# A change to a kernel

A Trainium2 kernel in raw Bass. Each change is traced through the code before it is run; then its result is given, and at the end why.

## The inputs

From the reference program:

~~~python
kernel_name = 'mk_decoder_preln_d1_seqx_r8_2ab441'
~~~

The reference program's inputs, by name, type and shape:

~~~text
x: float32 [4, 256, 128]
ctx_1024: float32 [4, 256, 128]
L0_attn_W_qkv: float32 [3072, 128]
L0_attn_b_qkv: float32 [3072]
L0_attn_W_o: float32 [128, 1024]
L0_attn_b_o: float32 [128]
L0_xattn_Wq: float32 [128, 128]
L0_xattn_bq: float32 [128]
L0_xattn_Wk: float32 [128, 128]
L0_xattn_bk: float32 [128]
L0_xattn_Wv: float32 [128, 128]
L0_xattn_bv: float32 [128]
L0_xattn_Wo: float32 [128, 128]
L0_xattn_bo: float32 [128]
L0_ffn_Wr: float32 [128, 8]
L0_ffn_br: float32 [8]
L0_ffn_W1: float32 [8, 128, 512]
L0_ffn_b1: float32 [8, 512]
L0_ffn_W2: float32 [8, 512, 128]
L0_ffn_b2: float32 [8, 128]
~~~

## The kernel

This version passes the check below. Parts that the changes do not touch are left out, as marked.

~~~python
from contextlib import ExitStack
import concourse.bass as bass
from concourse import mybir
F32 = mybir.dt.float32
F32R = mybir.dt.float32r
BF16 = mybir.dt.bfloat16
U32 = mybir.dt.uint32
ALU = mybir.AluOpType
ACT = mybir.ActivationFunctionType
AX = mybir.AxisListType.X
P = 128
B, S, D = 4, 256, 128
NT = B * S // P
TPB = S // P
H, E1 = 16, 64
HP = H // 2
DH = 8
NE, HID = 8, 512
NC = HID // P
EPS_LN, EPS_RMS = 1e-5, 1.1920929e-07
MASKED = -1.0e38
WARM_UP = 13
PARTS_Q = (0, 0, 0, 1, 1, 2)
PARTS_K = (0, 1, 2, 0, 1, 0)
MAX_ROW = DH * len(PARTS_Q)
LAST = D - 1
LOW = 32
LAST_HALF = NE // 2
DT, ST = TPB, NT - TPB
PAIRS = 2 * ST * P
CAP = 256
SPARE = PAIRS // (CAP + 1)
NS = NE + SPARE
ROW = D + 4
ORDER = tuple(range(NE // 2)) + tuple(j for i in range(SPARE) for j in ((NE + i, NE // 2 + i) if i < NE // 2 else (NE + i,)))
# ... lines 36 to 42 stand in the diff
    if value > 0:
        eng.wait_ge(sem, value)
def decoder_layer(nc, x, ctx_in, w_qkv, b_qkv, w_o, b_o, wq, bq, wk, bk, wv, bv, wo, bo,
                  wr, br, w1, b1, w2, b2, out):
    ctx = ExitStack()
    with ctx:
        def sb(name, shape, dt=F32):
            return ctx.enter_context(nc.sbuf_tensor(name, shape, dt))
        def sem(name):
            return ctx.enter_context(nc.semaphore(name))
        resid = sb("resid", [P, NT, D])
        def overlay(*layouts):
            made = []
            for n, layout in enumerate(layouts):
                kept = ctx if n == len(layouts) - 1 else ExitStack()
                made += [kept.enter_context(nc.sbuf_tensor(name, [P, cols], dt)) for name, cols, dt in layout]
# ... lines 59 to 66 stand in the diff
            [("wk_blk", 2048, F32), ("g_hi", 2048, F32R)], [("ctxT", 1024, F32), ("k_f", 1024, F32)],
            [("ovw", 4096, F32R)], [("q_mem1", 8192, BF16)])
        ovw = ovw[:, :].rearrange("p (r k n) -> p r k n", r=2, k=4)
        hid = [w[:, :].rearrange("p (c n) -> p c n", c=NC) for w in (hid_hi, hid_lo)]
        wk_blk = wk_mem[:, :].rearrange("p (hh n) -> p hh n", n=2 * D)
        q_mem = [q_mem0, q_mem1]
        q_st = [q_mem[b // 2][:, :].rearrange("p (r g n) -> p r g n", r=2, g=HP)[:, b % 2] for b in range(B)]
        px, w2_hi, g_lo, t_hi, t_lo = overlay(
            [("px", 4096, F32), ("w2_hi", 4096, F32R)],
            [("g_lo", 2048, F32R), ("t_hi", 3072, F32R), ("t_lo", 3072, F32R)])
        G = [w[:, :].rearrange("p (h n) -> p h n", n=D) for w in (g_hi, g_lo)]
        t_ring = [w[:, :].rearrange("p (h q) -> p h q", q=S) for w in (t_hi, t_lo)]
        yg = px[:, 0:PAIRS].rearrange("p (n d) -> p n d", d=D)
        px = px[:, :].rearrange("p (r n) -> p r n", r=2)
        wvT, v_sb, w1_hi = overlay([("wvT", 2048, F32R), ("v_sb", 2048, F32)], [("w1_hi", 4096, F32R)])
        wvT = wvT[:, :].rearrange("p (i n) -> p i n", i=2)
        v_sb = v_sb[:, :].rearrange("p (k n) -> p k n", k=2)
        p01, w1_lo, w2_lo, w1_raw, w2_raw = overlay(
            [("p01", H * S + H * P + HP * S, F32)], [("w1_lo", 4096, F32R), ("w2_lo", 4096, F32R)],
            [("w1_raw", 4096, F32), ("w2_raw", 4096, F32)])
        p0 = p01[:, 0:H * S].rearrange("p (h q) -> p h q", h=H)
        p1 = p01[:, H * S:H * S + H * P].rearrange("p (h q) -> p h q", h=H)
        zT = p01[:, H * S + H * P:].rearrange("p (c q) -> p c q", c=HP)
        wq_c = p01[:, 0:1024].rearrange("p (hh d) -> p hh d", d=D)
        wo_nat = p01[:, 6144:7168]
        ctx_nat = p01[:, 7168:8192].rearrange("p (t d) -> p t d", d=D)
        w1_p = [w[:, :].rearrange("p (e n) -> p e n", n=HID) for w in (w1_hi, w1_lo)]
        w2_p = [w[:, :].rearrange("p (n d) -> p n d", d=D) for w in (w2_hi, w2_lo)]
        w1_last = sb("w1_last", [P, LAST_HALF, HID])
        b_nat = sb("b_nat", [P, HP, 3])
        wgtT, yrow, woT = overlay([("wgtT", DT * P, F32R), ("yrow", 2 * CAP, F32)], [("woT", HP * D, F32)])
        yrow = yrow[:, :].rearrange("p (r n) -> p r n", r=2)
        woT = woT[:, :].rearrange("p (c d) -> p c d", d=D)
        n_parts, w1_late, nT, x_f = overlay([("n_parts", 2 * NT * P, F32R)], [("w1_late", LAST_HALF * HID, F32)], [("nT", NT * P, F32), ("x_f", 1024, F32)])
        last_halves = w1_last, w1_late[:, :].rearrange("p (e n) -> p e n", n=HID)
        n_parts = n_parts[:, :].rearrange("p (i n) -> p i n", i=2)
        x_f = x_f[:, :].rearrange("p (r n) -> p r n", r=2)
        negmax = sb("negmax", [P, 2, H])
        psums = sb("psums", [P, 2, H])
        rsum = sb("rsum", [P, 2, H])
        norm = sb("norm", [P, NT, D])
        stats = sb("stats", [P, NT, 6])
        mv = sb("mv", [P, 3, NT, 2])
        rstd = sb("rstd", [P, 3, NT])
        tmp8 = sb("tmp8", [P, 3, NT])
# ... lines 112 to 119 stand in the diff
        v_heads = v_pad[:, :, 0:(DH + 1) * H].rearrange("p t (h d) -> p t h d", d=DH + 1)
        n2T = sb("n2T", [P, S])
        q_f, q_r, q_part, x_lo = overlay([("q_f", S, F32), ("q_r", S, F32), ("q_part", 3 * S, BF16)],
                                         [("x_lo", 1024, F32R)])
        q_part = q_part[:, :].rearrange("p (i n) -> p i n", i=3)
        x_p = [w[:, :].rearrange("p (r n) -> p r n", r=2) for w in (x_hi, x_lo)]
        mneg = sb("mneg", [P, TPB, H])
        m_rest = sb("m_rest", [P, TPB, H])
        m_split = sb("m_split", [P, TPB, 2, 3, HP], BF16)
        m_part = sb("m_part", [3 * H, S], BF16)
        o_raw = sb("o_raw", [P, 4, S])
        k_r = o_raw[:, :, :].rearrange("p a n -> p (a n)")
        yT, y_dense = o_raw[:, 0:2, :], o_raw[:, 2, :]
        r_den = sb("r_den", [P, TPB, 16])
        o_n = sb("o_n", [P, TPB, D])
        oT = sb("oT", [P, S])
        wx = sb("wx", [P, 4, D])
        wqk = sb("wqk", [P, 2, D])
        bqk = sb("bqk", [P, 2])
        brow = sb("brow", [P, 3, D])
        wr_sb = sb("wr_sb", [P, NE])
        wr_last = sb("wr_last", [P, NE])
        b2_sb = sb("b2_sb", [P, D])
        pick_f = sb("pick_f", [P, NE])
        pick = sb("pick", [P, NE, P], F32R)
        ident = sb("ident", [P, P])
        ident_b = sb("ident_b", [P, P], BF16)
        mask = sb("mask", [P, 4, P], BF16)
        half = sb("half", [P, NT])
        score = sb("score", [P, NT, NE])
        top = sb("top", [P, NT, 8])
        top_i = sb("top_i", [P, NT, 8], U32)
        top_f = sb("top_f", [P, NT, 2])
        iota8 = sb("iota8", [P, NE])
        gate = sb("gate", [P, 4, NT])
# ... lines 155 to 157 left out
        xrow = sb("xrow", [P, ST, 2, ROW])
        pad = sb("pad", [P, ROW])
# ... lines 160 to 163 left out
        hots = [sb(f"hot{g}", [P, 2 * (t1 - t0) + 1, NE], BF16) for g, (t0, t1) in enumerate(ROUTED[:2])]
# ... lines 165 to 181 left out
        b2col = sb("b2col", [P, NS])
        xs = nc.dram_tensor("xs", [NS * CAP, ROW], F32, kind="Internal").ap()
        ys = nc.dram_tensor("ys", [PAIRS, D], F32, kind="Internal").ap()
        ps = ctx.enter_context(nc.psum_tensor("ps", [P, 8, 512], F32))
# ... lines 186 to 190 left out
        s_const = sem("s_const")
# ... lines 192 to 194 left out
        s_bias_in, s_wprep, s_q_prep, s_v_prep = sem("s_bias_in"), sem("s_wprep"), sem("s_q_prep"), sem("s_v_prep")
# ... lines 196 to 201 left out
        s_v, s_v_ev = sem("s_v"), sem("s_v_ev")
        s_z, s_z_ev = sem("s_z"), sem("s_z_ev")
        s_mv2, s_n2, s_xb2 = sem("s_mv2"), sem("s_n2"), sem("s_xb2")
        s_misc, s_misc_ev = sem("s_misc"), sem("s_misc_ev")
        s_qpart, s_qfree = sem("s_qpart"), sem("s_qfree")
        s_qst = [sem(f"s_qst{b}") for b in range(B)]
        s_mst = [sem(f"s_mst{b}") for b in range(B)]
        s_mx, s_mx_ev, s_msplit = sem("s_mx"), sem("s_mx_ev"), sem("s_msplit")
        s_st, s_px, s_pv, s_pv_ev = sem("s_st"), sem("s_px"), sem("s_pv"), sem("s_pv_ev")
        s_mv3, s_n3 = sem("s_mv3"), sem("s_n3")
        s_wdiff, s_wr = sem("s_wdiff"), sem("s_wr")
        s_wlast = [sem(f"s_wlast{i}") for i in range(2)]
        s_whi, s_wlo, s_w2hi, s_w2lo = sem("s_whi"), sem("s_wlo"), sem("s_w2hi"), sem("s_w2lo")
        s_pick, s_b2, s_zero = sem("s_pick"), sem("s_b2"), sem("s_zero")
        s_b1 = [sem(f"s_b1{i}") for i in range(2)]
        s_score, s_ed, s_wgt = sem("s_score"), sem("s_ed"), sem("s_wgt")
        s_gt, s_xf, s_xhi, s_xlo = sem("s_gt"), sem("s_xf"), sem("s_xhi"), sem("s_xlo")
        s_h, s_ha, s_hd, s_y = sem("s_h"), sem("s_ha"), sem("s_hd"), sem("s_y")
        s_yT = sem("s_yT")
        s_tab, s_init, s_copied, s_hot, s_pos, s_spare = (
            sem(n) for n in ("s_tab", "s_init", "s_copied", "s_hot", "s_pos", "s_spare"))
        s_xs, s_xr = sem("s_xs"), [sem(f"s_xr{i}") for i in range(3)]
        s_ovw = [sem(f"s_ovw{i}") for i in range(2)]
        s_b2T, s_yev, s_gate = sem("s_b2T"), sem("s_yev"), sem("s_gate")
        s_rank, s_rank_ev = sem("s_rank"), sem("s_rank_ev")
        s_ys = [sem(f"s_ys{i}") for i in range(2)]
        s_yg, s_sum = [sem(f"s_yg{i}") for i in range(B - 1)], sem("s_sum")
# ... lines 229 to 236 stand in the diff
            for (i, s0), ns in ((it, counts), (it2, counts2)):
                for s, n in enumerate(ns, s0):
# ... lines 239 to 244 stand in the diff
            1: [("T", 0, 4)],
            2: [("Z", -1, 2), ("T", 0, 5)],
            3: [("Z", -1, 3)],
            4: [("PJ", -1), ("T", 0, 6), ("T", 0, 7)],
            5: [("V", 0, 0)],
            6: [("n2T", -1), ("V", 0, 1), ("T", 1, 0)],
            7: [("T", 1, 1)],
            8: [("Z", 0, 0), ("T", 1, 2)],
            9: [("q", -1), ("Z", 0, 1)],
            10: [("T", 1, 3)],
        }
        slots = [[("T", 0, 0)], [("T", 0, 1)]]
        for b in range(B):
            at = {s: [(kind, b + db, *n) for kind, db, *n in units if 0 <= b + db < B] for s, units in BESIDE.items()}
            if b == 0:
                at = {s: [k for k in units if k not in (("T", 0, 4), ("T", 0, 5))] for s, units in at.items()}
                for s, u in zip((0, 1, 2, 2), range(2, 6)):
                    at.setdefault(s, []).append(("T", 0, u))
            for s in range(12):
                slot = [("S", b, s)]
                units = sorted(at.get(s, []), key=lambda k: IN_SLOT.index(k[0]))
                if b == 0 and s < 10:
                    units += [("P", 0, s)]
                maxima_now, turn = max_plan.get((b, s), ([], []))
                units = maxima_now[:1] + units + maxima_now[1:] + turn
                slots.append(slot + units)
        last = B - 1
        for b in range(B):
# ... lines 273 to 288 stand in the diff
                if b == 0:
                    slot += tail.get(g, [])
                if g in (2, 4, 6):
                    slot += [("CO", b, g // 2 - 1)]
                if g == 0 and 1 <= b < last:
                    slot += [("CO", b - 1, 3)]
                slot += maxima_now[1:2] + turn + (tail.get(g, []) if b else []) + maxima_now[2:] + more.get((b, g), [])
                slots.append(slot)
        x_units, i = [], 0
        while i < len(SEQ):
            n = 2 if SEQ[i + 1:i + 2] and SEQ[i + 1][0] == SEQ[i][0] else 1
            x_units.append(tuple(range(i, i + n)))
            i += n
        x_of = {i: (x, h) for x, tiles in enumerate(x_units) for h, i in enumerate(tiles)}
        x_kind = [SEQ[tiles[0]][0] for tiles in x_units]
        slots.append([("CO", last, 3), ("oq0", last), ("oT0", last), ("W2", 0, 5), ("oq1", last), ("oT1", last),
                      ("wo", last), ("W2", 0, 6), ("OV", 0), ("WU", 0)])
        beside = {(0, 1, "h"): [("W2", 0, 7)], (2, 0, "h"): [("NT", 2)], (2, 1, "h"): [("RT", 2)],
                  (3, 0, "h"): [("EX", 0)], (3, 1, "h"): [("GS", 0), ("EX", 1)], (4, 0, "h"): [("EX", 2)],
                  (4, 1, "h"): [("GT", 0)], (5, 1, "h"): [("WT", 0), ("GS", 1)]}
        y_done = {}
        for i in range(len(SEQ) + 1):
            slot = [("X", x) for x, tiles in enumerate(x_units) if x == i == 0 or x and tiles[0] == i + 1]
            for u in range(2):
                if i:
                    slot += [("Y", i - 1, u)]
                    kind, j = SEQ[i - 1]
                    if u == 1 and kind == "S":
# ... lines 317 to 319 left out
                slot += beside.get((i, u, "y"), [])
                if i < len(SEQ):
                    slot += [("H", i, u)]
                slot += beside.get((i, u, "h"), [])
            if i == NS + 2:
                slot += [("B2", 0)]
            slots.append(slot)
        slots.append([("YD", 0), ("YO", 0)])
        MISC = ("PJ", "n2T", "q", "mT", "oq0", "oT0", "oq1", "oT1", "wo", "NT", "RT", "WT", "BT", "YT", "YO")
        misc_at = {k: i for i, k in enumerate(k for slot in slots for k in slot if k[0] in MISC)}
        X_BANK, R_BANK = 6, 5
        ring = [k for slot in slots for k in slot if k[0] in "TVZ"]
        ring_bank = {k: 3 + i % 3 for i, k in enumerate(ring)}
        G_BANK, Y_BANK = (0, 1, 2, 7), {"D": 4, "S": 3}
        def score_bank(k):
            return k % 3
        def out_bank(m):
            return 3 + m % 2
        def hidden_bank(n):
            return (5, 1, 2, 0)[n % NC]
        def last_in(bank, users):
            return max((n for n, used in users if used == bank), default=-1)
        score_banks = [score_bank(k) for k in range(2 * HP * B)]
        hidden_banks = [hidden_bank(n) for n in range(2 * len(SEQ))]
        flat = [k for slot in slots for k in slot]
        max_bank, max_before, in_bank = {}, {}, {}
        z_all = flat.index(("Z", B - 1, 3))
        for at, key in enumerate(flat):
# ... lines 348 to 355 stand in the diff
        block = ctx.enter_context(nc.Block())
        def split(eng, step, dst, src, rest, done, before):
            eng.tensor_copy(dst[0], src).then_inc(done, 1)
            eng.wait_ge(done, before + 1)
            step(eng.tensor_tensor(rest, src, dst[0], ALU.subtract))
            eng.tensor_copy(dst[1], rest).then_inc(done, 1)
            eng.wait_ge(done, before + 2)
            eng.tensor_tensor(dst[2], rest, dst[1], ALU.subtract).then_inc(done, 1)
        def split_q(eng, step, b):
            eng.wait_ge(s_misc_ev, misc_at[("q", b)] + 1)
            if b >= 1:
                eng.wait_ge(s_qst[b - 1], 16 * 12)
            split(eng, step, [q_part[:, i, :] for i in range(3)], q_f[:, :], q_r[:, :], s_qpart, 3 * b)
        def load_qkv(eng, i):
            eng.dma_start(w_in[:, 768 * i:768 * (i + 1)].rearrange("p (hh n) -> p hh n", hh=2),
                          w_qkv.rearrange("(hh p c) d -> p hh (c d)", p=P, c=3)[:, 2 * i:2 * i + 2, :]
                          ).then_inc(s_w[i], 16)
        @block.sync
        def _(sp):
            for i in range(2):
                sp.dma_start(resid[:, 4 * i:4 * i + 4, :], x.rearrange(tiles, p=P)[:, 4 * i:4 * i + 4, :]
                             ).then_inc(s_x[i], 16)
            for i in (0, 2):
                load_qkv(sp, i)
            sp.dma_start(wo_nat, w_o).then_inc(s_wo, 16)
            sp.dma_start(ctx_nat, ctx_in.rearrange(tiles, p=P)).then_inc(s_ctx, 16)
            for i, w in enumerate((wq, wk, wv, wo)):
                sp.dma_start(wx[:, i, :], w).then_inc(s_wx, 16)
            with nc.allow_non_contiguous_dma(reason="128 biases, in the order of the permuted columns"):
                for i, v in enumerate((bq, bk)):
                    for par in range(2):
                        sp.dma_start(bqk[64 * par:64 * par + 64, i:i + 1],
                                      v[64 * par:64 * par + 64].rearrange("(g d) -> d g", d=DH)).then_inc(s_ffnb, 16)
            for i, v in enumerate((b_o, bv, bo)):
# ... lines 390 to 395 left out
            for par in range(2):
                for n, part in enumerate(PARTS_K):
                    r = 64 * par + DH * n
                    sp.dma_start(k_st[r:r + DH, :, :], k_part[64 * par:64 * par + 64, part, :]).then_inc(s_kst, 16)
            def stack_q(b):
                sp.wait_ge(s_qpart, 3 * (b + 1))
                sp.wait_ge(s_qfree, b // 2 + 1)
                for par in range(2):
                    for n, part in enumerate(PARTS_Q):
                        r = 64 * par + DH * n
                        sp.dma_start(q_st[b][r:r + DH, :, S * par:S * par + S],
                                     q_part[64 * par:64 * par + 64, part, :]
                                     ).then_inc(s_qst[b], 16)
            def stack_m(b):
                sp.wait_ge(s_misc_ev, misc_at[("mT", b)] + 1)
                for par in range(2):
                    r = 64 * par + MAX_ROW
                    sp.dma_start(q_st[b][r:r + 3, :, S * par:S * par + S], m_part[24 * par:24 * par + 24, :]
# ... lines 414 to 419 left out
            sp.dma_start(xs.rearrange("(n p) d -> p n d", p=P), pad[:, :].unsqueeze(1).to_broadcast([P, 2 * NS, ROW])
# ... lines 421 to 430 left out
            sp.wait_ge(s_misc, misc_at[("PJ", B - 1)] + 1)
# ... lines 432 to 457 left out
            for i, (n0, n1) in enumerate(XR_PARTS):
                sp.dma_start(xr[:, 2 * n0:2 * n1, :], xs.rearrange("(n p) d -> p n d", p=P)[:, 2 * n0:2 * n1, :]
                             ).then_inc(s_xr[i], 16)
            def spare_weights(o):
# ... lines 462 to 464 left out
                for k, w in enumerate((w1_hi, w1_lo, w2_hi, w2_lo)):
# ... lines 466 to 469 left out
            sp.wait_ge(s_st, 2 * HP * B)
# ... lines 471 to 473 left out
            for n in range(2):
                sp.wait_ge(s_ys[n], 32 * len(range(n, NS, 2)))
            for b in range(B - 1):
# ... lines 477 to 479 left out
            for b in range(B - 1):
# ... lines 481 to 484 left out
            sp.dma_start(out.rearrange(tiles, p=P)[:, ST:NT, :], resid[:, ST:NT, :]).then_inc(s_out, 16)
            sp.wait_ge(s_out, 16 * B)
        @block.gpsimd
        def _(pool):
# ... lines 489 to 532 left out
            pool.wait_ge(s_n1, NT)
            pool.wait_ge(s_wx, 112)
            pool.tensor_tensor(resid[:, :, :], resid[:, :, :],
                               brow[:, 0:1, :].to_broadcast([P, NT, D]), ALU.add).then_inc(s_xb, 1)
            pool.wait_ge(s_set_ev, KEYS_OUT)
            split(pool, step, [k_part[:, i, :] for i in range(3)], k_f[:, :], k_r, s_kpart, 0)
            pool.memset(q_mem0[:, :].bitcast(F32), 0.0).then_inc(s_qfree, 1)
# ... lines 540 to 550 left out
            def norm_3(b):
                if b == B - 1:
                    pool.wait_ge(s_misc, misc_at[("n2T", b)] + 1)
                    step(pool.memset(norm[:, ST:NT, LAST:D], 1.0))
# ... lines 555 to 588 left out
            def collect(j):
                pool.wait_ge(s_misc_ev, misc_at[("YT", j)] + 1)
                for h in range(2):
                    pool.indirect_dma_start(ys, bass.IndirectOffsetOnAxis(xr[:, 2 * ORDER[j] + h, D:D + 1].bitcast(U32), 0),
# ... lines 593 to 626 left out
            pool.wait_ge(s_t_lo, HP * B)
# ... lines 628 to 630 left out
            pool.wait_ge(s_misc, misc_at[("PJ", B - 1)] + 1)
# ... lines 632 to 666 left out
            for j in range(NS):
                collect(j)
            for b in range(B - 1):
                add_pairs(b)
        @block.tensor
        def _(pe):
# ... lines 673 to 699 left out
            def ring_free(key):
                k = ring.index(key)
                if k >= 3:
                    kind, b, i = ring[k - 3]
                    if kind == "T":
                        pe.wait_ge(s_t_lo, HP * b + i + 1)
# ... lines 706 to 709 left out
                return ps[:, ring_bank[key], :]
            def n_of(c0, n):
                return [n_parts[:, i, c0:c0 + n] for i in range(2)]
            def t_of(b, u):
                if b == 0:
                    pe.wait_ge(s_set_lo, 2 + u // 2)
                bank = ring_free(("T", b, u))
                for h in (2 * u, 2 * u + 1):
                    last = products(bank[:, S * (h % 2):S * (h % 2) + S], [g[:, h, :] for g in G], n_of(S * b, S))
                last.then_inc(s_t, 1)
            def prepare(n):
                bank = 6 + n % 2
# ... lines 722 to 731 left out
                cols = ps[:, bank, :].rearrange("p (c n) -> p c n", n=P)
# ... lines 733 to 739 left out
                for c in range(4):
# ... lines 741 to 747 left out
                    elif n < 8:
                        if c == 0:
                            last = pe.matmul(ps[:, bank, :], wqk[:, 1, :], ctxT[:, 512 * (n % 2):512 * (n % 2) + 512],
# ... lines 751 to 754 left out
            def scores(b, s):
                k = 12 * b + s
                ge(pe, s_exp, k - 2)
                bank = ps[:, k % 3, :]
                if s % 3 < 2:
                    u = HP * b + 2 * (s // 3) + s % 3
                    pe.wait_ge(s_t_lo, u + 1)
                    for a, t in ((0, 0), (1, 0), (0, 1)):
                        pe.matmul(bank, n_parts[:, a, S * b:S * b + P], t_ring[t][:, 2 * (u % 6):2 * (u % 6) + 2, :],
                                  start=(a + t == 0), stop=False)
                    pe.matmul(bank.rearrange("p (h q) -> p h q", h=2)[:, :, 0:P], ident_b[:, :], mask[:, 0:2, :],
                              start=False, stop=True).then_inc(s_sc, 1)
                else:
                    u = HP * b + 2 * (s // 3)
                    for a, t in ((0, 0), (1, 0), (0, 1)):
                        pe.matmul(bank, n_parts[:, a, S * b + P:S * b + S], t_ring[t][:, 2 * (u % 6):2 * (u % 6) + 4, P:S],
                                  start=(a + t == 0), stop=False)
                    pe.matmul(bank, ident_b[:, :], mask[:, :, :], start=False, stop=True).then_inc(s_sc, 1)
            def values(b, i):
# ... lines 774 to 776 left out
                bank = ring_free(("V", b, i))
                kt, hf = i % 2, i // 2
                products(bank, n_of(S * b + P * kt, P), [wvT[:, j, 512 * hf:512 * hf + 512] for j in range(2)]
                         ).then_inc(s_v, 1)
            def heads_out(b, zu):
                bank = ring_free(("Z", b, zu))
                pe.wait_ge(s_exp, 12 * b + 3 * zu + 3)
                pe.wait_ge(s_v_ev, 4 * b + 2 * (zu // 2) + 2)
                for pair in (2 * zu, 2 * zu + 1):
                    c0 = S * (pair % 2)
                    for kt in range(2):
                        for hp in range(2):
                            h = 2 * pair + hp
                            v = v_sb[:, kt, E1 * h:E1 * h + E1]
                            o = bank[64 * hp:64 * hp + 64, c0:c0 + S]
# ... lines 792 to 796 left out
            def project(b):
                if b == 0:
                    pe.wait_ge(s_set_ev, N1T_OUT + 2)
                misc(("PJ", b))
                pe.wait_ge(s_z_ev, 4 * b + 4)
                for i in range(TPB):
                    for c in range(HP):
                        last = pe.matmul(ps[:, 7, P * i:P * i + P], zT[:, c, P * i:P * i + P], woT[:, c, :],
                                         start=(c == 0), stop=(c == HP - 1))
                last.then_inc(s_misc, 1)
            def misc(key):
                if misc_at[key] == 0:
                    pe.wait_ge(s_vx_ev, 2)
                ge(pe, s_misc_ev, misc_at[key])
            def query(b, n):
                if n == 0:
                    misc(("n2T", b))
                    pe.wait_ge(s_n2, TPB * (b + 1))
                    for i in range(TPB):
                        last = pe.transpose(ps[:, 7, P * i:P * i + P], norm[:, TPB * b + i, :], ident[:, :])
                else:
                    misc(("q", b))
                    last = pe.matmul(ps[:, 7, 0:S], wqk[:, 0, :], n2T[:, :], start=True, stop=True)
                last.then_inc(s_misc, 1)
            def max_scores(b, u):
                g, qt = u // 2, u % 2
                if u == 0:
                    pe.wait_ge(s_qst[b], 16 * 12)
                    if b == 0:
                        pe.wait_ge(s_kst, 16 * 12)
# ... lines 827 to 835 stand in the diff
            def max_turn(b):
                misc(("mT", b))
                pe.wait_ge(s_msplit, b + 1)
                for i in range(TPB):
                    last = pe.matmul(ps[0:3 * H, 7, P * i:P * i + P], m_split[:, i, :, :, :].rearrange("p r n g -> p (r n g)"),
                                     ident_b[:, :], start=True, stop=True)
                last.then_inc(s_misc, 1)
            def cross_scores(b, g, kt):
                if g == 0 and kt == 0:
                    pe.wait_ge(s_mst[b], 16 * 2)
                k = 2 * (HP * b + g) + kt
                if k < 3:
                    pe.wait_ge(s_exp, 12 * B - 2 + k)
                else:
                    pe.wait_ge(s_px, last_in(score_banks[k], enumerate(score_banks[:k])) + 1)
                pe.matmul(ps[:, score_banks[k], :], k_st[:, g, S * b + P * kt:S * b + P * kt + P], q_st[b][:, g, :],
                          start=True, stop=True).then_inc(s_st, 1)
            def cross_out(b, g4):
                pe.wait_ge(s_px, 16 * b + 4 * g4 + 4)
                m = 2 * b + g4 // 2
                if m < 2:
                    pe.wait_ge(s_z_ev, 4 * B)
                else:
                    pe.wait_ge(s_pv_ev, last_in(out_bank(m), ((n, out_bank(n)) for n in range(m))) + 1)
                for kt in range(2):
                    for j in range(4):
                        h = 2 * g4 + j // 2 + 8 * (j % 2)
                        p = px[:, g4 % 2, 1024 * (j // 2) + 512 * kt + S * (j % 2):][:, 0:S]
# ... lines 864 to 866 left out
            def out_step(b, n):
# ... lines 868 to 877 left out
                else:
                    misc(("wo", b))
# ... lines 880 to 883 left out
            def expert_step(kind, n):
                misc((kind, n))
                if kind == "NT":
                    pe.wait_ge(s_n3, ROUTED[n][1])
                    for i, t in enumerate(range(*ROUTED[n])):
                        rows = norm[:, t, :] if t >= ST else xrow[:, t, 0, 0:D]
                        last = pe.transpose(ps[:, 7, P * i:P * i + P], rows, ident[:, :])
                elif kind == "RT":
                    pe.wait_ge(s_pick, 3)
                    for i, t in enumerate(range(*ROUTED[n])):
                        last = pe.matmul(ps[:, 7, NE * i:NE * i + NE], nT[:, P * t:P * t + P], wr_sb[:, :],
                                         start=True, stop=True)
                elif kind == "BT":
                    pe.wait_ge(s_b2, 32)
                    last = pe.transpose(ps[:, 7, 0:P], b2_sb[:, :], ident[:, :])
                elif kind == "WT":
                    pe.wait_ge(s_wgt, 1)
                    for t in range(DT):
                        last = pe.transpose(ps[0:LOW + NE, 7, P * t:P * t + P], wgt_p[:, t, :].bitcast(F32), ident[:, :])
                elif kind == "YT":
                    pe.wait_ge(s_yev, n + 1)
                    for h in range(2):
                        last = pe.transpose(ps[:, 7, P * h:P * h + P], yT[:, n % 2, P * h:P * h + P], ident[:, :])
                else:
                    pe.wait_ge(s_yT, 1)
                    for t in range(DT):
                        last = pe.transpose(ps[:, 7, P * t:P * t + P], y_dense[:, P * t:P * t + P], ident[:, :])
                last.then_inc(s_misc, 1)
            def ranks(g):
# ... lines 913 to 919 stand in the diff
                pe.wait_ge(s_hot, 2 * g + 1)
                count = ps[:, R_BANK, 0:NE * (n + 1)].rearrange("p (j e) -> p j e", e=NE)
                pe.matmul(count, below[:, :], one[:, :, :], start=True, stop=False)
                if g == 1:
                    pe.wait_ge(s_hot, 2)
                    pe.matmul(count, ones[:, :], seen[:, :].unsqueeze(1).to_broadcast([P, n + 1, NE]), start=False, stop=False)
                for j in range(n):
                    last = pe.matmul(count[:, j + 1:n + 1, :], ones[:, :], one[:, j:j + 1, :].to_broadcast([P, n - j, NE]),
                                     start=False, stop=(j == n - 1))
                last.then_inc(s_rank, 1)
            def rows_in(x):
                if x == 0:
                    pe.wait_ge(s_mx_ev, 16 * B)
                elif x_kind[x - 1] == "D":
                    pe.wait_ge(s_xf, x_kind[:x].count("D"))
                else:
                    pe.wait_ge(s_xlo, x)
                if x == x_kind.index("D"):
                    pe.wait_ge(s_misc_ev, misc_at[("WT", 0)] + 1)
                for n, i in enumerate(x_units[x]):
                    kind, j = SEQ[i]
                    if kind == "D":
                        last = pe.matmul(ps[:, X_BANK, CAP * n:CAP * n + CAP], pick[:, j, :], wgtT[:, :], start=True, stop=True)
                    else:
                        j = ORDER[j]
                        pe.wait_ge(s_xr[next(q for q, (n0, n1) in enumerate(XR_PARTS) if j < n1)], 16)
                        for h in range(2):
                            c0 = CAP * n + P * h
                            last = pe.transpose(ps[:, X_BANK, c0:c0 + P], xr[:, 2 * j + h, 0:D], ident[:, :])
                last.then_inc(s_gt, 1)
            def warm():
                pe.wait_ge(s_px, last_in(1, enumerate(score_banks)) + 1)
                for i in range(WARM):
                    pe.matmul(ps[:, 1, :], ident_b[:, :], mask[:, :, :], start=True, stop=True)
            def hidden(i, u):
# ... lines 955 to 958 left out
                bank = hidden_banks[n]
# ... lines 960 to 965 left out
                before = last_in(bank, enumerate(hidden_banks[:n]))
                if before >= 0:
                    pe.wait_ge(s_hd, before + 1)
                elif bank < 3:
                    pe.wait_ge(s_px, last_in(bank, enumerate(score_banks)) + 1)
                else:
                    pe.wait_ge(s_rank_ev, 2)
                for n in range(2):
# ... lines 974 to 978 left out
                    last = products(ps[:, bank, CAP * n:CAP * n + CAP], w,
                                    [part[:, x % 2, CAP * half_x:CAP * half_x + CAP] for part in x_p])
                last.then_inc(s_h, 1)
            def combine(i, u):
                kind, at = SEQ[i]
                j = ORDER[at] if kind == "S" else at
                bank = ps[:, Y_BANK[kind], 0:CAP]
                if u == 0 and (kind == "D" or j < NE):
                    pe.wait_ge(s_w2lo, j + 1)
                if at == 0 and u == 0:
                    pe.wait_ge(s_pv_ev, last_in(Y_BANK[kind], ((m, out_bank(m)) for m in range(2 * B))) + 1)
# ... lines 990 to 994 left out
                for n in range(2):
# ... lines 996 to 1001 left out
                    pe.matmul(bank, w[0], h[0], start=(opens and n == 0), stop=False)
                    pe.matmul(bank, w[1], h[0], start=False, stop=False)
                    last = pe.matmul(bank, w[0], h[1], start=False, stop=(closes and n == 1))
# ... lines 1005 to 1007 left out
            for at, slot in enumerate(slots):
                if at == 2:
                    n_turn(1)
                for kind, b, *i in slot:
# ... lines 1012 to 1025 left out
                    elif kind == "MX":
                        max_scores(b, *i)
                    elif kind == "mT":
# ... lines 1029 to 1031 left out
                    elif kind == "CO":
                        cross_out(b, *i)
                    elif kind in ("oq0", "oT0", "oq1", "oT1", "wo"):
                        out_step(b, ("oq0", "oT0", "oq1", "oT1", "wo").index(kind))
# ... lines 1036 to 1045 left out
                    elif kind == "PS":
                        ranks(b)
                    elif kind in ("NT", "RT", "BT", "WT", "YT", "YO"):
                        expert_step(kind, b)
        @block.scalar
        def _(act):
# ... lines 1052 to 1086 left out
            def t_high(b, u):
                k = HP * b + u
                act.wait_ge(s_t, k + 1)
                if k >= 6:
                    last_use = k - 6
                    act.wait_ge(s_sc, 12 * (last_use // HP) + 3 * (last_use % HP // 2) + 3)
                bank = ps[:, ring_bank[("T", b, u)], :]
                act.copy(t_ring[0][:, 2 * (k % 6):2 * (k % 6) + 2, :], bank.rearrange("p (h q) -> p h q", h=2)
                         ).then_inc(s_t_hi, 1)
            def probabilities(b, u):
                k = 12 * b + u
                act.wait_ge(s_max, k + 1)
                bank = ps[:, k % 3, :]
# ... lines 1100 to 1104 left out
                for i, h in enumerate(heads):
                    dst = p0[:, h, :] if kt == 0 else p1[:, h, :]
                    last = act.activation(dst, bank[:, n * i:n * i + n], ACT.Exp, bias=negmax[:, kt, h:h + 1],
# ... lines 1108 to 1117 left out
            def max_out(b):
                act.wait_ge(s_misc, misc_at[("mT", b)] + 1)
# ... lines 1120 to 1127 left out
            def cross_probabilities(b, g, kt):
                k = 2 * (HP * b + g) + kt
# ... lines 1130 to 1132 left out
                act.activation(px[:, (g // 2) % 2, c0:c0 + 512], ps[:, score_banks[k], :], ACT.Exp,
                               scale=SCALE_X).then_inc(s_px, 1)
            def cross_copy(b, i):
# ... lines 1136 to 1138 left out
                if i == 0:
                    ge(act, s_misc, misc_at[("oq1", b - 1)] + 1 if b else 0)
# ... lines 1141 to 1182 left out
            def expert_copy(kind, n):
# ... lines 1184 to 1187 left out
                elif kind == "NT":
# ... lines 1189 to 1205 left out
            for at, slot in enumerate(slots):
# ... lines 1207 to 1211 left out
                for kind, b, *i in slot:
# ... lines 1213 to 1220 left out
                    elif kind == "mT":
# ... lines 1222 to 1224 left out
                    elif kind == "CO" and i[0] % 2 == 1:
                        cross_copy(b, i[0] // 2)
                    elif kind in ("oT0", "oT1"):
                        out_copy(b, int(kind == "oT1"))
                    elif kind == "WS":
                        weight_high(*i)
                    elif kind == "W2":
# ... lines 1232 to 1236 left out
                    elif kind == "XC":
# ... lines 1238 to 1240 left out
                    elif kind in ("NT", "EX", "BT", "WT", "YD"):
                        expert_copy(kind, b)
        @block.vector
        def _(dve):
# ... lines 1245 to 1285 left out
            def t_low(b, u):
                k = HP * b + u
                dve.wait_ge(s_t_hi, k + 1)
                bank = ps[:, ring_bank[("T", b, u)], :]
                heads = slice(2 * (k % 6), 2 * (k % 6) + 2)
                dve.tensor_tensor(t_ring[1][:, heads, :], bank.rearrange("p (h q) -> p h q", h=2),
# ... lines 1292 to 1341 left out
            def cross_max(b, u):
                g, qt = u // 2, u % 2
                dve.wait_ge(s_mx, 16 * b + u + 1)
                dve.tensor_reduce(mneg[:, qt, :].rearrange("p (r g) -> p r g", r=2)[:, :, g],
                                  ps[:, max_bank[("MX", b, u)], :].rearrange("p (h k) -> p h k", h=2), AX, ALU.max,
                                  negate=True).then_inc(s_mx_ev, 1)
            def split_max(b):
                whole = mneg[:, :, :].rearrange("p t (r g) -> p t r g", r=2)
                rest = m_rest[:, :, :].rearrange("p t (r g) -> p t r g", r=2)
                part = [m_split[:, :, :, i, :] for i in range(3)]
                if b >= 1:
                    dve.wait_ge(s_misc, misc_at[("mT", b - 1)] + 1)
                dve.wait_ge(s_mx_ev, 16 * (b + 1))
                step(dve.tensor_copy(part[0], whole))
                step(dve.tensor_tensor(rest, whole, part[0], ALU.subtract))
                step(dve.tensor_copy(part[1], rest))
                dve.tensor_tensor(part[2], rest, part[1], ALU.subtract).then_inc(s_msplit, 1)
# ... lines 1359 to 1362 left out
            def cross_normalise(b, qt):
# ... lines 1364 to 1366 left out
                for par in range(2):
                    src = turned[:, :, :, :].rearrange("p g (a r) c -> p g a r c", r=2)[:, :, :, par, 0:DH]
                    den = r_den[:, qt, :].rearrange("p (g a r) -> p g a r", g=4, r=2)[:, :, :, par]
                    last = (dve.tensor_tensor(o_n[:, qt, 64 * par:64 * par + 64].rearrange("p (g a d) -> p g a d", g=4, d=DH),
                                           src, den.unsqueeze(3).to_broadcast([P, 4, 2, DH]), ALU.mult))
                last.then_inc(s_misc_ev, 1)
            def cross_residual(b):
                dve.wait_ge(s_misc, misc_at[("wo", b)] + 1)
                dve.wait_ge(s_xb2, b + 1)
                residual(2, b, s_misc_ev, misc_at[("wo", b)] + 1, s_mv3)
            def best_two(n):
                t0, t1 = ROUTED[n]
                ts = slice(t0, t1)
                dve.wait_ge(s_misc, misc_at[("RT", n)] + 1)
                dve.tensor_copy(score[:, ts, :], ps[:, 7, 0:(t1 - t0) * NE].rearrange("p (t e) -> p t e", e=NE)
                                ).then_inc(s_misc_ev, 1)
                dve.wait_ge(s_misc_ev, misc_at[("RT", n)] + 1)
# ... lines 1384 to 1407 left out
            def gates():
                ts = slice(ST, NT)
# ... lines 1410 to 1462 left out
            def spares():
# ... lines 1464 to 1477 left out
                dve.tensor_reduce(b2col[:, NE:NS], spare[:, 1, :, :], AX, ALU.add).then_inc(s_spare, 1)
            def gated(x):
# ... lines 1480 to 1483 left out
                dve.tensor_tensor(x_f[:, n % 2, :].rearrange("p (e q) -> p e q", e=2),
                                  ps[:, X_BANK, :].rearrange("p (e q) -> p e q", e=2),
                                  nT[:, ST * P:NT * P].unsqueeze(1).to_broadcast([P, 2, CAP]), ALU.mult).then_inc(s_xf, 1)
# ... lines 1487 to 1501 left out
            def finish_rows():
                dve.wait_ge(s_misc, misc_at[("YO", 0)] + 1)
                dve.wait_ge(s_n3, NT)
                dve.tensor_tensor(resid[:, ST:NT, :], ps[:, 7, 0:CAP].rearrange("p (t d) -> p t d", d=D),
                                  resid[:, ST:NT, :], ALU.add).then_inc(s_misc_ev, 1)
            pending = []
            for slot in slots[2:]:
                fresh = [k for k in slot if k[0] == "T" or k in (("P", 0, 2), ("P", 0, 3))]
                if slot[0][0] == "S":
                    maxima(*slot[0][1:])
                    pending, fresh = fresh, pending
                else:
                    fresh, pending = pending + fresh, []
                for kind, b, u in fresh:
                    if kind == "T":
                        t_low(b, u)
                    else:
                        prepare_low(u - 2)
                for kind, b, *i in slot:
                    if kind == "V":
                        values_out(b, *i)
                    elif kind == "P" and i[0] >= 8:
                        cross_values(i[0] - 8)
                    elif kind == "PJ":
                        self_residual(b)
                    elif kind == "MX":
                        cross_max(b, *i)
                        if i[0] == 2 * HP - 1:
                            split_max(b)
                    elif kind in ("oq0", "oq1"):
                        cross_normalise(b, int(kind == "oq1"))
                    elif kind == "wo":
                        cross_residual(b)
                    elif kind == "RT":
                        best_two(b)
                    elif kind == "GT":
# ... lines 1538 to 1544 stand in the diff
                    elif kind == "OV":
                        spares()
                    elif kind == "H":
                        relu_low(b, *i)
                    elif kind == "X":
                        if x_kind[b] == "D":
                            gated(b)
                        rows_low(b)
                    elif kind == "YT":
                        rows_out(b)
                    elif kind == "YO":
                        finish_rows()
_INS = ['x', 'ctx_1024', 'L0_attn_W_qkv', 'L0_attn_b_qkv', 'L0_attn_W_o', 'L0_attn_b_o',
        'L0_xattn_Wq', 'L0_xattn_bq', 'L0_xattn_Wk', 'L0_xattn_bk', 'L0_xattn_Wv', 'L0_xattn_bv',
        'L0_xattn_Wo', 'L0_xattn_bo', 'L0_ffn_Wr', 'L0_ffn_br', 'L0_ffn_W1', 'L0_ffn_b1', 'L0_ffn_W2', 'L0_ffn_b2']
def kernel(**inputs):
    import numpy as _np
    import concourse.bacc as _bacc
    from concourse import mybir as _mybir
    from concourse.bass_utils import run_bass_kernel_spmd as _run
    nc = _bacc.Bacc("TRN2", target_bir_lowering=False, num_devices=1)
    arrays, args = {}, []
    for name in _INS:
        a = _np.ascontiguousarray(inputs[name])
        arrays[f"in_{name}"] = a
        args.append(nc.dram_tensor(f"in_{name}", a.shape, _mybir.dt.from_np(a.dtype), kind="ExternalInput").ap())
    shape = arrays["in_x"].shape
    args.append(nc.dram_tensor("out_dram", shape, _mybir.dt.float32, kind="ExternalOutput").ap())
# ... lines 1573 to 1575 left out
~~~

## The check

Each version is built for the chip and then run in the instruction-level simulator with its race detector on. The run must end, and the outputs must be finite and agree with the reference within bounds. A version can fail by a data race, a semaphore race, a deadlock, NaN or inf, wrong values, a read of memory that it has not written, or a refusal by the build. The simulator fills memory that was never written with NaN and refuses most reads of bytes that still belong to an earlier tile.

## Change 1, to the kernel above

~~~diff
--- before.py
+++ after.py
@@ -36,7 +36,7 @@
 SEQ = tuple([("S", j) for j in range(NS)] + [("D", e) for e in range(NE)])
 ROUTED = ((0, 2 * TPB), (2 * TPB, ST), (ST, NT))
 FIRST_OUT = 3
-WARM = 24
+WARM = 8
 TWO_ONES = 1.0 + 0x3F80 / 2.0 ** 23
 SCALE_X = float(DH) ** -0.5
 def ge(eng, sem, value):
@@ -59,8 +59,9 @@
                 if kept is not ctx:
                     kept.close()
             return made
-        w_in, q_mem0, hid_hi, hid_lo = overlay([("w_in", 4096, F32)], [("q_mem0", 8192, BF16)],
-                                               [("hid_hi", 2048, F32R), ("hid_lo", 2048, F32R)])
+        w_in, q_mem0, xr = overlay([("w_in", 4096, F32)], [("q_mem0", 8192, BF16)], [("xr", 2 * NS * ROW, F32)])
+        xr = xr[:, :].rearrange("p (n d) -> p n d", d=ROW)
+        k_st, hid_hi, hid_lo = overlay([("k_st", HP * NT * P, BF16)], [("hid_hi", 2048, F32R), ("hid_lo", 2048, F32R)])
         w_nat = w_in[:, 0:3072].rearrange("p (hh c d) -> p hh c d", c=3, d=D)
         wv_c = w_in[:, 3072:4096].rearrange("p (hh d) -> p hh d", d=D)
         wk_mem, g_hi, ctxT, k_f, ovw, q_mem1 = overlay(
@@ -112,8 +113,6 @@
         negm = sb("negm", [P, 3, NT])
         x_hi, k_part = overlay([("x_hi", 1024, F32R)], [("k_part", 3 * NT * P, BF16)])
         k_part = k_part[:, :].rearrange("p (i n) -> p i n", i=3)
-        xr, k_st = overlay([("xr", 2 * NS * ROW, F32)], [("k_st", HP * NT * P, BF16)])
-        xr = xr[:, :].rearrange("p (n d) -> p n d", d=ROW)
         k_mem = k_st
         k_st = k_st[:, :].rearrange("p (g n) -> p g n", g=HP)
         v_pad = sb("v_pad", [P, NT, (DH + 1) * H + 32])
@@ -229,8 +228,8 @@
         tiles = "b (i p) d -> p (b i) d"
         MAXIMA = (((2, 5), (1, 1, 1, 2, 2, 1, 1), (3, 0), (1, 1, 2, 2, 1), (3, 5)),
                   ((3, 5), (1, 2, 1, 2, 2, 1, 1), (B, 0), (2, 2, 2), (B, 4)),
-                  ((B, 3), (1, 2, 2, 2, 2), (B + 1, 0), (1, 2, 2, 2), (B + 1, 4)),
-                  ((B + 1, 5), (2, 3, 3), (B + 2, 0), (3, 3, 1, 1), (B + 2, 5)))
+                  ((B, 3), (1, 2, 2, 2, 2), (B + 1, 0), (1, 2, 2, 2), (B + 1, 4)))
+        MX_BESIDE = 6
         max_plan = {}
         for b, (it, counts, it2, counts2, turn) in enumerate(MAXIMA):
             units = [("MX", b, u) for u in range(2 * HP)]
@@ -239,6 +238,8 @@
                     max_plan.setdefault((i, s), ([], []))[0].extend(units[:n])
                     units = units[n:]
             max_plan.setdefault(turn, ([], []))[1].append(("mT", b))
+        for u in range(MX_BESIDE):
+            max_plan.setdefault((B + 2, u), ([], []))[0].append(("MX", B - 1, u))
         IN_SLOT = ("V", "T", "n2T", "q", "Z", "PJ")
         BESIDE = {
             0: [("V", -1, 2), ("V", -1, 3)],
@@ -273,16 +274,18 @@
             units = [("oq0", b - 1), ("oT0", b - 1), ("oq1", b - 1), ("oT1", b - 1), ("wo", b - 1)] if b else \
                 [("V", last, 2), ("V", last, 3), ("Z", last, 2), ("Z", last, 3), ("PJ", last), ("n2T", last), ("q", last)]
             tail = {}
-            for g, unit in zip(((0, 0, 1, 2, 3, 5.5, 6.5), (1.5, 2.5, 3, 4.5, 5.5), (0.5, 1.5, 2, 3, 3.5), (-1, 0, 0.5, 1.5, 2))[b], units):
+            for g, unit in zip(((0, 0, 1, 2, 3, 5.5, 6.5), (1.5, 2.5, 3, 4.5, 5.5), (0.5, 1.5, 2, 3, 3.5), ())[b], units):
                 tail.setdefault(g, []).append(unit)
             more = {(1, 4): [("WS", 0, 0)], (1, 5): [("WS", 0, 1)], (1, 6): [("WS", 0, 2)],
                     (1, 7): [("WS", 0, 3), ("BT", 0)], (2, 0): [("WS", 0, 4)], (2, 1): [("WS", 0, 5)],
-                    (2, 2): [("WS", 0, 6)], (2, 3): [("WS", 0, 7)], (2, 4): [("XC", 0)], (2, 5): [("W2", 0, 0)],
-                    (2, 7): [("W2", 0, 1), ("NT", 0)], (3, 0): [("XC", 1), ("PS", 0)], (3, 1): [("W2", 0, 2)],
-                    (3, 2): [("PX", 0)], (3, 3): [("W2", 0, 3)], (3, 4): [("NT", 1)], (3, 5): [("RT", 1), ("XC", 2)],
-                    (3, 6): [("W2", 0, 4)], (3, 6.5): [("PS", 1)]}
+                    (2, 4): [("WS", 0, 6), ("XC", 0)], (2, 6): [("NT", 0), ("WS", 0, 7)], (2, 7): [("RT", 0), ("W2", 0, 0)],
+                    (3, 0): [("PS", 1)], (3, 0.5): [("PL", 1)], (3, 3): [("W2", 0, 4)]}
             if b == last:
-                slots.append([("CO", b - 1, 3), ("RT", 0), ("oq0", b - 1)])
+                rest = [("MX", b, u) for u in range(MX_BESIDE, 2 * HP)]
+                slots.append(rest[0:1] + [("CO", b - 1, 3)] + rest[1:3] + [("PS", 0), ("XC", 1), ("oq0", b - 1)] + rest[3:4] +
+                             [("oT0", b - 1), ("W2", 0, 1), ("oq1", b - 1)] + rest[4:5] + [("oT1", b - 1), ("PL", 0),
+                              ("W2", 0, 2), ("wo", b - 1)] + rest[5:] + [("W2", 0, 3), ("mT", b), ("PX", 0), ("NT", 1), ("XC", 2),
+                              ("RT", 1)])
             for g in range(HP):
                 maxima_now, turn = max_plan.get((B + b, g), ([], []))
                 slot = [("CS", b, g, 0)] + tail.get(g - 0.5, []) + more.get((b, g - 0.5), []) + maxima_now[:1] + [("CS", b, g, 1)]
@@ -348,8 +351,11 @@
             if key[0] == "MX":
                 n = len(max_bank)
                 bank = 6 if at < z_all or n % 2 == 0 else 5
+                if key[1] == B - 1 and key[2] >= MX_BESIDE:
+                    bank = (0, 1, 2, 6)[(key[2] - MX_BESIDE) % 4]
                 max_bank[key], max_before[key], in_bank[bank] = bank, in_bank.get(bank, 0), n + 1
         first_in_5 = next(k for k in max_bank if max_bank[k] == 5)
+        all_in_5 = in_bank[5]
         XR_PARTS = ((0, 2), (2, 6), (6, NS))
         N1T_OUT = 6
         KEYS_OUT = N1T_OUT + 8
@@ -827,9 +833,12 @@
                         pe.wait_ge(s_vx_ev, 1)
                 if ("MX", b, u) == first_in_5:
                     pe.wait_ge(s_z_ev, 4 * B)
+                bank = max_bank["MX", b, u]
+                if bank < 3 and max_before["MX", b, u] == 0:
+                    pe.wait_ge(s_px, last_in(bank, enumerate(score_banks[:2 * HP * (B - 1)])) + 1)
                 ge(pe, s_mx_ev, max_before[("MX", b, u)])
                 for par in range(2):
-                    last = pe.matmul(ps[:, max_bank[("MX", b, u)], S * par:S * par + S],
+                    last = pe.matmul(ps[:, bank, S * par:S * par + S],
                                      q_st[b][:, g, S * par + P * qt:S * par + P * qt + P],
                                      k_st[:, g, S * b:S * b + S], start=True, stop=True)
                 last.then_inc(s_mx, 1)
@@ -913,7 +922,7 @@
                 one = hots[g]
                 n = one.shape[1] - 1
                 if g == 0:
-                    pe.wait_ge(s_mx_ev, 16 * B)
+                    pe.wait_ge(s_mx_ev, all_in_5)
                 else:
                     pe.wait_ge(s_rank_ev, g)
                 pe.wait_ge(s_tab, 9)
@@ -1538,7 +1547,7 @@
                         gates()
                     elif kind == "GS":
                         two_gates(b)
-                    elif kind == "PS":
+                    elif kind == "PL":
                         places(b)
                     elif kind == "PX":
                         carry()
~~~

### Trace

1. Diff inventory, in order.
- `WARM` 24 to 8: number of warm matmuls into bank 1.
- First overlay: the last layout becomes `xr` instead of `hid_hi, hid_lo`. A new overlay pairs `k_st` with `hid_hi, hid_lo`.
- The old `xr, k_st` overlay is removed.
- `MAXIMA` loses its fourth row; `MX_BESIDE = 6`, so six units of batch 3 go beside batch 2's cross scores.
- `tail`/`more` are rescheduled, with a long slot before batch 3's cross scores.
- `max_bank`: late batch 3 maxima use banks 0, 1, 2, 6. `all_in_5` is new.
- `max_scores` gains an `s_px` wait; `ranks(0)` waits `all_in_5`; the DVE runs `places` at `PL`.

2. `WARM`: `warm()` writes bank 1 with start and stop and increments nothing. Fewer matmuls alter only timing.

3. Overlay sizes per partition. `PAIRS` = 2*6*128 = 1536, `SPARE` = 1536 // 257 = 5, `NS` = 13, `ROW` = 132.
- `w_in`: 4096*4 = 16384 bytes. `q_mem0`: 8192*2 = 16384 bytes.
- `xr`: 2*13*132*4 = 13728 bytes.
- `k_st`: 8*8*128*2 = 16384 bytes. `hid_hi` + `hid_lo`: 16384 bytes.

4. How does `overlay` reserve space? `kept = ctx if n == len(layouts) - 1 else ExitStack()`, then `kept.close()` for the others. Only the last layout stays allocated. Nothing pads to the largest layout, so an earlier layout is protected only over the last one's extent. The other overlays, checked:
- the `wk_mem` group ends with 16384 bytes, its maximum;
- the `px` group ends with 8192 columns, equal to the first;
- `wvT`: 4096 and 4096 columns; `p01`: 8192 in all three;
- `wgtT`: 768 columns, then `woT` with 1024;
- `n_parts`: 2048, 2048, 2048;
- `x_hi` 4096 bytes, then `k_part` 6144; the `q_f` group 3584 bytes, then `x_lo` 4096.
Each surviving layout is at least as large as its predecessors. The old `xr, k_st` pair obeyed this too, with the larger `k_st` last. The new first group breaks it: 13728 survives and 16384 was used. The last 2656 bytes of `w_in` and `q_mem0` are free once `xr` is entered.

5. Who gets those bytes? The next allocation is the new overlay's `k_st`. With the scoped allocation that makes the overlays alias at all, it starts right after `xr`, at offset 13728 (a multiple of 32). Thus `k_st` bytes 0 to 2655 are `q_mem0` bytes 13728 to 16383. In bf16 elements: `k_st` columns 0..1327 are `q_mem0` 6864..8191. That is all of `k_st` group 0 (1024 columns) plus 304 columns of group 1. On the other side, `q_st[1]` starts at 4096, so its element 2768 onward is involved: group 5 from column 208, and groups 6 and 7. Both sides are live data.

6. Are their writes ordered? Pool runs `split(pool, step, [k_part...], ..., s_kpart, 0)`, then `pool.memset(q_mem0[:, :].bitcast(F32), 0.0).then_inc(s_qfree, 1)`. The memset covers all 128 partitions and the aliased tail. SP issues `sp.dma_start(k_st[r:r + DH, :, :], k_part[...]).then_inc(s_kst, 16)` before `stack_q`, and the first `s_qfree` wait printed is inside `stack_q`. The wait ahead of the `k_st` DMAs is in left-out lines 390-395; their source needs only the split, which finishes before the memset starts. The memset itself has no printed wait on `s_kst`. If a hidden wait happened to be on `s_qfree`, this pair alone would be ordered.

7. A second pair avoids the hidden lines. `stack_q(1)` waits `s_qpart >= 6` and `s_qfree >= 1`, then writes `q_st[b][r:r + DH, :, ...]` for all eight groups, at rows 64*par + 8*n. These are the same rows as `k_st`. For groups 5 to 7 it lands in `k_st` group 0 and the start of group 1. PE reads those in `max_scores(b, 0)` and in `cross_scores(b, 0, kt)` for every batch. Batch 0's maxima wait only for `s_qst[0]` and `s_kst`. `split_q(1)` waits `misc_at[("q", 1)]` and `s_qst[0]`, neither being completion of all `k_st` group 0 reads: `cross_scores(3, 0, 0)` comes far later and legitimately needs the keys. So the data is overwritten whatever the schedule, and batch 0's reads around slot (2, 5) have no wait that orders them with that DMA.
`max_scores(1, ...)` waits `s_qst[1]`, so those reads are ordered, but the bytes then hold query parts instead of keys.

8. `hid_hi, hid_lo` over `k_st`: the first `hidden` matmul follows all `CS` matmuls in PE order, and the TensorE page says matmuls complete in program order. The ACT write behind `s_h` is therefore after the last `k_st` read.
`xr` over `q_mem0`: the loading DMA's waits are partly left out (432 to 457); undecided, and not needed.

9. New PSUM banks. Batch 3 units 6..15 use 0, 1, 2, 6, 0, 1, 2, 6, 0, 1. For unit 6, bank 0, `last_in` over the first 48 score banks is 45, so `s_px >= 46`; banks 1 and 2 give 47 and 48. Those evacuate the old scores. Unit 10 waits `max_before` = 55 on `s_mx_ev`, the read of unit 6. `cross_scores(3, 0, 0)` reuses bank 0, but waits `s_mst[3]`, which follows `split_max(3)` and `s_mx_ev >= 64`. Every maxima read is over by then.

10. `ranks(0)` in bank 5: batch 3 units 0..5 are n = 48..53, odd ones in bank 5, so `all_in_5` = 54. Later maxima never use bank 5. `PX` comes after `PL` 0, and `RT` 0 before `PS` 0; no cyclic wait appears in the printed lines. `misc_at` is recomputed from the same slots.

11. Weighing. The reordered schedule and PSUM waits hold where printed. The fault is the allocation: `xr` as surviving layout is 2656 bytes short, so `k_st` shares bytes with the tail of `q_mem0`. Live keys would be overwritten, but unordered accesses come first: Pool's zeroing of `q_mem0` against the key DMAs, and batch 1's query DMAs against PE reads of `k_st`. The forecast is a data race reported by the detector, with wrong values the next most likely report.

Verdict before the run: it fails with a data race (chance of passing: 4 in 100).

### Result

The version failed with a data race.

~~~text
RaceCondition: Single-core race (core 0)
WRITE(k_st) without proper synchronization with prior op WRITE(w_in) which is DVE instruction #20, but this WRITE is only synchronized with DVE instructions through #16.
Prior Instruction I-4088 : DVE TensorCopy out=[dt.float32@w_in_set+3199:[[4096, 128], [128, 8]]] in=[dt.float32@b_nat_set+2:[[24, 128], [3, 8]]]  update:S[s_bias_in]++1
Current Instruction I-384 :  PL Memset out=[dt.float32@k_st_set:[[4096, 128], [1, 4096]]] mode=Const constant=1065369472  update:S[s_const]++1
~~~

## Trying a fix

Steps 4 and 5 found this. Pool's `k_st` fill is ordered only through DVE #16. DVE #20 writes `w_in` columns 3199 to 4095 in steps of 128, and from 3455 on they lie past `xr`'s 3432 columns. `xr` must reserve 4096 columns.

~~~diff
--- before.py
+++ after.py
@@ -60,6 +60,6 @@
                     kept.close()
             return made
-        w_in, q_mem0, xr = overlay([("w_in", 4096, F32)], [("q_mem0", 8192, BF16)], [("xr", 2 * NS * ROW, F32)])
-        xr = xr[:, :].rearrange("p (n d) -> p n d", d=ROW)
+        w_in, q_mem0, xr = overlay([("w_in", 4096, F32)], [("q_mem0", 8192, BF16)], [("xr", 4096, F32)])
+        xr = xr[:, 0:2 * NS * ROW].rearrange("p (n d) -> p n d", d=ROW)
         k_st, hid_hi, hid_lo = overlay([("k_st", HP * NT * P, BF16)], [("hid_hi", 2048, F32R), ("hid_lo", 2048, F32R)])
         w_nat = w_in[:, 0:3072].rearrange("p (hh c d) -> p hh c d", c=3, d=D)
~~~

All three layouts now take 16384 bytes, so `k_st` starts past both `w_in` and `q_mem0`. The two groups together take 32768 bytes, as in the passing version, so space should suffice. The view keeps its 26 rows of 132. What remains is the new schedule: the left-out waits before the `xr` load over `q_mem0`, and a possible deadlock or second race that this race hid. The printed waits look sound, so passing is likelier than not. Chance of passing: 77 in 100.

The patched version passed the check.

The pass confirms that room for 4096 columns clears the reported race and that no second fault hid behind it in the simulator; the patched version was not run on a chip. It cures the fault by removing the overlap and gives up nothing of the change, only 2656 spare bytes per partition. "`xr` must reserve 4096 columns" is too strong: `overlay` could instead keep its largest layout's room.

## Why change 1 failed

The deciding rule is in the code: `overlay` protects only the bytes of its last layout. Before the change `k_st` shared space only with `xr`, so its fill needed no order against `w_in`.

A chip would be harmed: the Trainium skill's architecture overview calls unsynchronised access to the same memory by engines a real hazard, and live keys would share bytes with query parts (not run).

The trace in hindsight. Steps 3 to 5 decided it. The pair that was reported was never named as a race, though step 4 noted that the `w_in` tail was free; the detector stopped on that pair, and no run tested those of steps 6 and 7 on their own.

Step 6 is false in "which finishes before the memset starts": `split` ends with an increment and no wait, and consecutive Pool instructions are not a barrier between cores. Step 7 is false in "wait only for `s_qst[0]` and `s_kst`": the printed lines of `max_scores` also wait on `s_vx_ev` and `s_mx_ev`. It is also false in "have no wait that orders them with that DMA": batch 0's maxima on groups 0 and 1 are units 0 to 3, in slots (2, 5) to (2, 8). PE issues `("q", 1)` only in slot (2, 9), and `split_q(1)` waits for that unit's `s_misc_ev`. These reads are therefore ordered before the DMA of `stack_q(1)`, and what remains of that pair is that the DMA overwrites keys that later reads need. Step 11 repeats the error where it counts batch 1's query DMAs against PE reads of `k_st` among the unordered accesses.

Step 6 also leaned on left-out lines 390-395. The patched version's pass agrees with steps 9 and 10 in the simulator and settles there what step 8 left undecided about `xr` over `q_mem0`.

To carry over. When a change regroups buffers in a helper that keeps only the last layout allocated, compare that layout's bytes with every earlier one, then ask which buffer is allocated next and who writes both.
